# A change to a kernel

A Trainium2 kernel in raw Bass for eight cores. Each change is traced through the code before it is run; then its result is given, and at the end why.

## The kernel

This version passes the check below. Parts that the changes do not touch are left out, as marked.

~~~python
import concourse.bass as bass
from concourse import mybir
from contextlib import ExitStack
F32 = mybir.dt.float32
F16 = mybir.dt.float16
ALU = mybir.AluOpType
ACT = mybir.ActivationFunctionType
AX_X = mybir.AxisListType.X
N, D, H = 1354, 128, 8
P = 128
CORES = 8
C = D * H
HEADS = D // CORES
EXTRA = 96
TILES = -(-N // P)
FULL = N // TILES
ROWS = FULL + 1
LASTROW = FULL * TILES
PADN = TILES * P
ROWPAD = TILES * ROWS
LEADROWS = 11
OUTROWS = 170
MINE = 182
HALF = MINE // 2
BLOCKS = [(0, HALF), (HALF, MINE - 1 - HALF)]
STREAM = (MINE - 1) * D
OBLOCKS = OUTROWS + 1
FIRST_ROWS = 36
STORES = [(0, 0, FIRST_ROWS), (0, FIRST_ROWS, BLOCKS[0][1] - FIRST_ROWS), (1, 0, BLOCKS[1][1])]
Z = 4
ZW = D // Z
LN_EPS = 1e-5
LOWEST = -3e38
MIN_NORM = 1e-15
MAX_NORM = 1.0 - 0.004
ARTANH_CLIP = 1.0 - 2.0 ** -23
ARTANH_MAX_NORM = 3.1063029
SCALE = float(D) ** -0.5
BANK = 512
PAIRS = 512
POOLW_QUIET = 520
EDGES = (0, BANK, N - BANK, N)
EXP_COLS = [(a, b - a) for a, b in zip(EDGES, EDGES[1:])]
SUMW = 339
SUM_COLS = [(c * SUMW, min(SUMW, N - c * SUMW)) for c in range(4)]
SLOTS = 3
LAST_BLOCK, EDGE = divmod(D + (HEADS - 1) * N, D)
LAST_COLS = [(max(0, g * SLOTS * D - EDGE), min(N, (g + 1) * SLOTS * D - EDGE)) for g in range(4)]
LEAST_SUM = 1e-37
EXTRA_TILES = [(0, 5), (5, 10), (10, TILES)]
VROW = H + 1
LEAD = 4
EXPS_AFTER = ((6,), (2, 5, 6))
MAXIMA_AFTER = ((4,), (1, 3, 4))
EXTRA_TURN = 3
K_ROWS = P - 2
WARM = (4, 2, 9, 8, 2, 0, 1)
LAG = 4
QUARTER = BANK // D
ROW_BANKS = [(b, QUARTER * b, min(QUARTER, TILES - QUARTER * b)) for b in range(-(-TILES // QUARTER))]
LAST_LAG = 2
QUIET = (HEADS - 1) * TILES - LEAD
OUT_ROWS = [HALF, LAST_BLOCK - HALF]
def stream_at(h):
    return LEADROWS * D + (h - 1) * N
def queries(h):
    return (0, N) if h else (N - EXTRA, EXTRA)
def order_of_maxima():
    order = [(h, s) for h in range(1, HEADS + 1) for s in range(TILES)]
    return order[:EXTRA_TURN] + [(0, 0)] + order[EXTRA_TURN:]
def max_tiles(h):
    return TILES if h else 1
def weighed_before(h):
    return len(EXTRA_TILES) + (h - 1) * TILES if h else 0
def parts_before(h):
    return len(EXTRA_TILES) + (h - 1) * 2 * TILES if h else 0
def lag_at(g):
    return max(LAST_LAG, LAG - max(0, g - QUIET + 1))
def sums_beside(h, i):
    g = (h - 1) * TILES + i
    return [(1 + n // TILES, n % TILES) for n in range(max(0, g - lag_at(g - 1)), g - lag_at(g) + 1)]
def sums_before(h):
    return 1 + (h - 1) * TILES if h else 0
def build_block(nc, x, x_mine, adj_t, adj_mine, w0_t, bias, carry, wqk, wv, wo, earlier, out):
    ctx = ExitStack()
    with ctx:
        def sb(name, shape, dt=F32):
            return ctx.enter_context(nc.sbuf_tensor(name, shape, dt))
        def ps(name, shape):
            return ctx.enter_context(nc.psum_tensor(name, shape, F32))
        def sem(name):
            return ctx.enter_context(nc.semaphore(name))
        q_split = nc.dram_tensor("q_split", (2 * H, STREAM), F16, kind="Internal").ap()
        k_split = nc.dram_tensor("k_split", (2 * H, STREAM), F16, kind="Internal").ap()
        pair_split = nc.dram_tensor("pair_split", (2 * H, STREAM // 2), F16, kind="Internal").ap()
        v_rows = nc.dram_tensor("v_rows", (STREAM, VROW), F32, kind="Internal").ap()
        o_cols = nc.dram_tensor("o_cols", (VROW, OBLOCKS * D), F32, kind="Internal").ap()
# ... lines 98 to 100 left out
        probs = [ring[:, t * N:(t + 1) * N] for t in range(TILES)]
        probs_extra = probs[TILES - 1][:, 0:TILES * EXTRA].rearrange("p (t u) -> p t u", u=EXTRA)
        ring_at = [0]
        def in_ring(words):
            ring_at[0] += words
            return ring[:, ring_at[0] - words:ring_at[0]]
# ... lines 107 to 115 left out
        stage = []
# ... lines 117 to 138 left out
        carry_sb = sb("carry_sb", [P, 2 * Z])
        v_stage = [sb(f"v_stage{k}", [P, D * VROW]) for k in range(2)]
        adj_max = sb("adj_max", [P, TILES])
        key_top = sb("key_top", [P, TILES], F16)
        top_max = sb("top_max", [P, 1])
        neg_top = sb("neg_top", [P, 1])
        row_max = sb("row_max", [P, TILES])
        top_one = sb("top_one", [1, 1])
        adj_shift = sb("adj_shift", [P, TILES])
        table_scratch = sb("table_scratch", [1, 1])
# ... lines 149 to 154 left out
        diff = [sb(f"diff{b}", [P, PAIRS]) for b in range(2)]
        q_ops = [sb(f"q_ops{b}", [P, PADN], F16) for b in range(3)]
        k_ops = [sb(f"k_ops{b}", [P, PADN], F16) for b in range(3)]
        pair_ops = [sb(f"pair_ops{b}", [K_ROWS, PAIRS], F16) for b in range(3)]
        v_sb = [sb(f"v_sb{b}", [P, TILES * VROW]) for b in range(2)]
        part_max = [sb(f"part_max{b}", [P, TILES, 2]) for b in range(2)]
        neg_max = [sb(f"neg_max{b}", [P, TILES], F16) for b in range(2)]
# ... lines 162 to 171 left out
        t_ps = ps("t_ps", [P, 3, BANK])
# ... lines 173 to 176 left out
        pair_ps = t_ps[:, 0:2, :].rearrange("p b c -> p (b c)")
# ... lines 178 to 181 left out
        x_loaded, w0_loaded, bias_loaded, w_loaded = sem("x_loaded"), sem("w0_loaded"), sem("bias_loaded"), sem("w_loaded")
        adj_loaded = [sem(f"adj_loaded{i}") for i in range(3)]
        adj_mine_loaded, mine_loaded, wo_loaded = sem("adj_mine_loaded"), sem("mine_loaded"), sem("wo_loaded")
        ident_set, pads_zeroed, pads_set, ones_set, o_pads_set = sem("ident_set"), sem("pads_zeroed"), sem("pads_set"), sem("ones_set"), sem("o_pads_set")
        stat_set, dve_step = sem("stat_set"), sem("dve_step")
        stat_ready, stat_done, scaled = sem("stat_ready"), sem("stat_done"), sem("scaled")
        rows_ready, rows_turned, rows_t_ready = sem("rows_ready"), sem("rows_turned"), sem("rows_t_ready")
        own_squared, mine_ready, mine_turned, kept_ready, blocks_ready = sem("own_squared"), sem("mine_ready"), sem("mine_turned"), sem("kept_ready"), sem("blocks_ready")
        w0_ready, mx_ready, mx_squared, dots_ready = sem("w0_ready"), sem("mx_ready"), sem("mx_squared"), sem("dots_ready")
        xt_ready, xt_last, sup_ready, support_ready = sem("xt_ready"), sem("xt_last"), sem("sup_ready"), sem("support_ready")
        adj_max_ready, top_turned, top_found, top_spread, adj_shift_ready = sem("adj_max_ready"), sem("top_turned"), sem("top_found"), sem("top_spread"), sem("adj_shift_ready")
        top_max_ready, key_top_ready, key_top_placed, row_max_ready, wpair_ready, table_loaded, ones_placed = sem("top_max_ready"), sem("key_top_ready"), sem("key_top_placed"), sem("row_max_ready"), sem("wpair_ready"), sem("table_loaded"), sem("ones_placed")
        e_ready = sem("e_ready")
        proj_done, high_done, low_done = sem("proj_done"), sem("high_done"), sem("low_done")
        qk_stored = [sem(f"qk_stored{i}") for i in range(len(STORES))]
        v_stored = [sem(f"v_stored{i}") for i in range(len(STORES))]
        ops_loaded = [sem(f"ops_loaded{b}") for b in range(3)]
        v_loaded = [sem(f"v_loaded{b}") for b in range(2)]
        neg_max_placed = [sem(f"neg_max_placed{b}") for b in range(2)]
        diff_ready, relu_ready = sem("diff_ready"), sem("relu_ready")
        singles_ready, singles_maxed = sem("singles_ready"), sem("singles_maxed")
        evens_ready, pairs_maxed = sem("evens_ready"), sem("pairs_maxed")
        neg_max_ready = sem("neg_max_ready")
        shifted_ready, exp_done = sem("shifted_ready"), sem("exp_done")
# ... lines 206 to 209 left out
        edge_placed, edge_added, last_turned, last_placed = sem("edge_placed"), sem("edge_added"), sem("last_turned"), sem("last_placed")
        o_turned, o_t_low, o_t_high, y_ready, y_added, out_stored = sem("o_turned"), sem("o_t_low"), sem("o_t_high"), sem("y_ready"), sem("y_added"), sem("out_stored")
        block = ctx.enter_context(nc.Block())
        def ops_of(h):
            return 6 * 16 * (h // 3 + 1)
        def placed_of(h):
            return 32 * (h // 2 + 1) - (16 if h % 2 == 0 else 0)
        def stored_of(h):
            return 64 * (h // 2 + 1) - (48 if h % 2 == 0 else 0)
        def after_tile(h, i):
            ahead, s = h + 1 + (i + LEAD) // TILES, (i + LEAD) % TILES
            return (ahead, s) if ahead <= HEADS else None
        def max_ps(m):
            first = m <= TILES
            return max_banks[m % 2 if first else 0], 2 if first or m == TILES + 1 else 1
        def pool_queries(h, i):
            return EDGES[2] if after_tile(h, i) else POOLW_QUIET
        def tile_before(h, i):
            g = (h - 1) * TILES + i - 1
            return (1 + g // TILES, g % TILES) if g >= 0 else None
        def pairs_beside(h, i):
            before = tile_before(h, i)
            return after_tile(*before) if before else None
        def sided_before(h, i):
            return max(0, (h - 1) * TILES + i - QUIET)
        MAXIMA = order_of_maxima()
        TURN = {tile: m for m, tile in enumerate(MAXIMA)}
        FIRST_MAXIMA = MAXIMA[:1 + TILES + LEAD]
        @block.sync
        def _(sp):
# ... lines 240 to 247 left out
            for i, (t0, t1) in enumerate(((0, 4), (4, 8), (8, TILES))):
                sp.dma_start(adj[:, t0:t1, :], adj_t.rearrange("(p t) n -> p t n", t=TILES)[:, t0:t1, :]).then_inc(adj_loaded[i], 16)
            sp.dma_start(wo_sb[:], wo.rearrange("p (h d) -> p h d", h=H)).then_inc(wo_loaded, 16)
            sp.dma_start(earlier_sb[:], earlier).then_inc(wo_loaded, 16)
            def load_operands(h):
                b, first = h % 3, stream_at(h)
                u0, n = queries(h)
                for i in range(2):
                    part = q_split[H * i:H * (i + 1), first + u0:first + u0 + n].unsqueeze(0).to_broadcast([2, H, n])
                    sp.dma_start(q_ops[b][2 * H * i:2 * H * (i + 1), 0:n], part).then_inc(ops_loaded[b], 16)
                for ops, arr, at, n in ((pair_ops[b], pair_split, first // 2, PAIRS), (k_ops[b], k_split, first, N)):
                    for r in (0, 2 * H):
                        sp.dma_start(ops[r:r + 2 * H, 0:n], arr[:, at:at + n]).then_inc(ops_loaded[b], 16)
            def load_v(h):
                b, first = h % 2, stream_at(h)
                src = v_rows[first:first + LASTROW, :].rearrange("(p t) c -> p (t c)", t=TILES)
                sp.dma_start(v_sb[b][0:FULL, :], src).then_inc(v_loaded[b], 16)
                sp.dma_start(v_sb[b][FULL:ROWS, 0:VROW], v_rows[first + LASTROW:first + N, :]).then_inc(v_loaded[b], 16)
            def place_neg_max(h):
                b, q = h % 2, q_ops[h % 3]
                if h:
                    sp.dma_start(q[K_ROWS:K_ROWS + 1, 0:LASTROW], neg_max[b][0:FULL, :]).then_inc(neg_max_placed[b], 16)
                    sp.dma_start(q[K_ROWS:K_ROWS + 1, LASTROW:N], neg_max[b][FULL:ROWS, 0:1]).then_inc(neg_max_placed[b], 16)
                else:
                    sp.dma_start(q[K_ROWS:K_ROWS + 1, 0:EXTRA], neg_max[b][0:EXTRA, 0:1]).then_inc(neg_max_placed[b], 16)
            def store_sums(h):
                b = h % 2
                if h:
                    for c, (c0, w) in enumerate(SUM_COLS):
                        at = D + (h - 1) * N + c0
                        sp.dma_start(o_cols[:, at:at + w], o_sb[32 * c:32 * c + VROW, 0:w]).then_inc(sums_stored[b], 16)
                else:
                    sp.dma_start(o_cols[:, D - EXTRA:D], o_sb[0:VROW, 0:EXTRA]).then_inc(sums_stored[b], 16)
            v_by_row = v_rows.rearrange("(r j) c -> r (j c)", j=D)
            def store_qk(i):
                k, p0, n = STORES[i]
                r0 = BLOCKS[k][0] + p0
                for w, (arr, width) in enumerate(((q_split, D), (k_split, D), (pair_split, D // 2))):
                    sp.wait_ge(low_done, 5 * k + min(2 * w + 2, 5))
                    sp.dma_start(arr[:, r0 * width:(r0 + n) * width].rearrange("r (p j) -> p r j", j=width),
                                 stage[k][w][p0:p0 + n, :, :]).then_inc(qk_stored[i], 16)
            def store_v(i):
                k, p0, n = STORES[i]
                r0 = BLOCKS[k][0] + p0
                sp.wait_ge(high_done, 7 * (k + 1))
                sp.dma_start(v_by_row[r0:r0 + n, :], v_stage[k][p0:p0 + n, :]).then_inc(v_stored[i], 16)
            sp.wait_ge(pads_set, 3)
            for b in range(3):
                sp.dma_start(q_ops[b][K_ROWS + 1:K_ROWS + 2, 0:N], k_ops[b][K_ROWS:K_ROWS + 1, 0:N]).then_inc(ones_placed, 16)
            store_qk(0)
            sp.wait_ge(ones_placed, 3 * 16)
            sp.wait_ge(qk_stored[0], 48)
            load_operands(1)
            load_operands(0)
# ... lines 302 to 306 left out
            for i in (1, 2):
                store_qk(i)
                store_v(i)
            sp.wait_ge(key_top_ready, TILES)
            for b in range(3):
                sp.dma_start(k_ops[b][K_ROWS + 1:K_ROWS + 2, 0:LASTROW], key_top[0:FULL, :]).then_inc(key_top_placed, 16)
                sp.dma_start(k_ops[b][K_ROWS + 1:K_ROWS + 2, LASTROW:N], key_top[FULL:ROWS, 0:1]).then_inc(key_top_placed, 16)
            for h in range(2):
                sp.wait_ge(neg_max_ready, h + 1)
                place_neg_max(h)
            for i in (1, 2):
# ... lines 318 to 350 left out
        def _(pool):
            nc.gpsimd.memset(ident[:], 0.0).then_inc(ident_set, 1)
            pool.wait_ge(ident_set, 1)
            nc.gpsimd.affine_select(out=ident[:], in_=ident[:], compare_op=ALU.not_equal, fill=1.0,
                                    base=0, pattern=[[-1, P]], channel_multiplier=1).then_inc(ident_set, 1)
            pool.wait_ge(ident_set, 2)
            nc.gpsimd.memset(o_rows[0][:], 1.0).then_inc(o_pads_set, 1)
            nc.gpsimd.memset(stat[:], 1.0).then_inc(stat_set, 1)
            for k in range(2):
                nc.gpsimd.memset(v_stage[k][:], 1.0).then_inc(ones_set, 1)
            pool.wait_ge(ones_set, 2)
            nc.gpsimd.memset(ones_row[:], 1.0).then_inc(ones_set, 1)
            pool.wait_ge(ones_set, 3)
            pads = q_ops + k_ops + pair_ops + v_sb + part_max
            for buf in pads:
                nc.gpsimd.memset(buf[:], 0.0).then_inc(pads_zeroed, 1)
            pool.wait_ge(pads_zeroed, len(pads))
            for buf in k_ops:
                nc.gpsimd.memset(buf[3 * P // 4:P, 0:N], 1.0).then_inc(pads_set, 1)
            pool.wait_ge(pads_set, 3)
            nc.gpsimd.memset(o_t[:], 0.0).then_inc(o_pads_set, 1)
            pool.wait_ge(w_loaded, 32)
            nc.gpsimd.tensor_tensor(wpair_sb[:], wqk_sb[:, 1, :, 1::2], wqk_sb[:, 1, :, 0::2], ALU.subtract).then_inc(wpair_ready, 1)
            tt = nc.gpsimd.tensor_tensor
            A = slice(0, ROWS)
            for t in range(TILES):
                pool.wait_ge(adj_max_ready, t + 1)
                nc.gpsimd.tensor_scalar(key_top[A, t:t + 1], adj_max[A, t:t + 1], 2.0 / SCALE, None, ALU.mult).then_inc(key_top_ready, 1)
                pool.wait_ge(key_top_ready, t + 1)
                nc.gpsimd.tensor_scalar(adj_shift[A, t:t + 1], key_top[A, t:t + 1], -SCALE, None, ALU.mult).then_inc(adj_shift_ready, 1)
            pool.wait_ge(e_ready, TILES)
            for h in range(1, HEADS + 1):
                for t in range(TILES):
                    pool.wait_ge(exp_done, parts_before(h) + 2 * t + 1)
                    cols = slice(0, pool_queries(h, t))
                    tt(probs[t][A, cols], probs[t][A, cols], adj[A, t, cols], ALU.mult).then_inc(pool_probs, 1)
        A = slice(0, ROWS)
        M = slice(0, HALF)
        def st(name, n=TILES):
            return stat[A, at_stat[name], 0:n]
        def own(name):
            return own_stat[M, at_own[name], :]
        B = TILES + 1
        def bank_of(k, c):
            return proj_bank[c if k == 0 else c % 4]
        y2 = stat[A, at_stat["x2"], TILES:B]
        k_bias = stat[A, at_stat["a"], TILES:B]
        @block.scalar
        def _(act):
            asked = [0]
            def answer(dst, src, func):
                asked[0] += 1
                act.wait_ge(stat_ready, asked[0])
                nc.scalar.activation(dst, src, func).then_inc(stat_done, 1)
            def load_table(func):
                act.wait_ge(ones_set, 3)
                nc.scalar.activation(table_scratch[:], ones_row[0:1, 0:1], func).then_inc(table_loaded, 1)
            def exp_adj(t):
                act.wait_ge(adj_shift_ready, t + 1)
                nc.scalar.activation(adj[A, t, :], adj[A, t, :], ACT.Exp, bias=adj_shift[A, t:t + 1], scale=2.0).then_inc(e_ready, 1)
# ... lines 411 to 444 left out
            for z in range(1, Z):
                nc.scalar.activation(block_t[:, z, :].rearrange("p (s r) -> p s r", s=2),
                                     s_ps[:, 2, 0:2 * D].rearrange("p (s r) -> p s r", r=D)[:, :, 0:HALF], ACT.Relu,
                                     scale=carry_sb[:, Z + z:Z + z + 1]).then_inc(kept_ready, 1)
            def high_part(k, c):
                n = BLOCKS[k][1]
                act.wait_ge(proj_done, 7 * k + c + 1)
                src = bank_of(k, c)[0:n, :]
                if c < 5:
                    r, w = 4 * (c % 2), c // 2
                    dst = stage[k][w][0:n, r:r + (4 if c < 4 else H), :]
                    src = src.rearrange("p (h j) -> p h j", j=D if c < 4 else D // 2)
                else:
                    dst = v_stage[k][0:n, (c - 5) * 64 * VROW:(c - 4) * 64 * VROW].rearrange("p (j k) -> p j k", k=VROW)[:, :, 0:H]
                    src = src.rearrange("p (j k) -> p j k", k=H)
                nc.scalar.activation(dst, src, ACT.Copy).then_inc(high_done, 1)
            def relu_diff(h, s):
                m = TURN[h, s]
                act.wait_ge(diff_ready, m + 1)
                if m >= 2:
                    act.wait_ge(pairs_maxed, m - 1)
                nc.scalar.activation(diff[m % 2][:], max_ps(m)[0][0], ACT.Relu).then_inc(relu_ready, 1)
            act.wait_ge(ones_set, 2)
            exps = [0]
            def next_exp():
                if exps[0] < TILES:
                    exp_adj(exps[0])
                    exps[0] += 1
# ... lines 473 to 477 left out
            def copy_sums(h):
                act.wait_ge(tile_summed, sums_before(h + 1))
                if h >= 1:
                    act.wait_ge(sums_stored[(h - 1) % 2], stored_of(h - 1))
                nc.scalar.activation(o_sb[:], o_ps[:, 0:SUMW], ACT.Copy).then_inc(sums_copied, 1)
            def copy_turned(i):
                act.wait_ge(o_pads_set, 2)
                act.wait_ge(wo_loaded, 32)
                act.wait_ge(o_turned, i + 1)
                n, at = OUT_ROWS[i], LEADROWS + i * HALF
                nc.scalar.activation(o_t[:, :, at:at + n], turn_ps[:, :, 0:n], ACT.Copy, scale=earlier_sb[:, 1:2]).then_inc(o_t_low, 1)
            for u, (h, s) in enumerate(FIRST_MAXIMA):
# ... lines 490 to 492 left out
                if u == TILES + 1:
                    for i in range(len(STORES)):
                        act.wait_ge(qk_stored[i], 48)
                    for c, (t0, t1) in enumerate(EXTRA_TILES):
                        act.wait_ge(shifted_ready, c + 1)
                        nc.scalar.activation(probs_extra[A, t0:t1, :], t_ps[A, c, 0:(t1 - t0) * EXTRA].rearrange("p (t u) -> p t u", u=EXTRA),
                                             ACT.Exp, scale=SCALE).then_inc(exp_done, 1)
            for h in range(1, HEADS + 1):
                for i in range(TILES):
                    if h >= 2:
                        act.wait_ge(tile_summed, sums_before(h - 1) + i + 1)
                    elif i == TILES - 1:
                        act.wait_ge(tile_summed, 1)
                    if i == (LAG if h < HEADS else LAST_LAG):
                        copy_sums(h - 1)
                    act.wait_ge(shifted_ready, parts_before(h) + 2 * i + 1)
                    nc.scalar.activation(probs[i][A, 0:EDGES[2]], pair_ps[A, 0:EDGES[2]], ACT.Exp, scale=SCALE).then_inc(exp_done, 1)
                    if after_tile(h, i):
                        relu_diff(*after_tile(h, i))
                    act.wait_ge(shifted_ready, parts_before(h) + 2 * i + 2)
                    third = third_ps[(h * TILES + i) % 2][A, 0:EXP_COLS[2][1]]
                    nc.scalar.activation(third, third, ACT.Exp, scale=SCALE).then_inc(exp_done, 1)
                    if (h, i) == (HEADS, 4):
                        copy_turned(0)
            copy_turned(1)
            act.wait_ge(tile_summed, sums_before(HEADS + 1))
            act.wait_ge(edge_added, 1)
            nc.scalar.activation(o_last[:], o_ps[:, 0:SLOTS * D], ACT.Copy).then_inc(sums_copied, 1)
        @block.vector
        def _(dve):
            steps = [0]
            asked = [0]
            def link(ins):
                steps[0] += 1
                ins.then_inc(dve_step, 1)
                dve.wait_ge(dve_step, steps[0])
            def ask(ins):
                asked[0] += 1
                ins.then_inc(stat_ready, 1)
            def answered():
                dve.wait_ge(stat_done, asked[0])
# ... lines 534 to 629 left out
            def adj_maximum(t):
                dve.wait_ge(adj_loaded[t // 4], 16)
                nc.vector.reduce_max(adj_max[A, t:t + 1], adj[A, t, :], AX_X).then_inc(adj_max_ready, 1)
            tiles_maxed = [0]
            def next_maximum():
                if tiles_maxed[0] < TILES:
                    adj_maximum(tiles_maxed[0])
                    tiles_maxed[0] += 1
# ... lines 638 to 685 left out
            def low_part(k, c):
                n = BLOCKS[k][1]
                dve.wait_ge(high_done, 7 * k + c + 1)
                r, rows = 4 * (c % 2), 4 if c < 4 else H
                part = stage[k][c // 2]
                tt(part[0:n, H + r:H + r + rows, :], bank_of(k, c)[0:n, :].rearrange("p (h j) -> p h j", j=D if c < 4 else D // 2),
                   part[0:n, r:r + rows, :], ALU.subtract).then_inc(low_done, 1)
            next_maximum()
            for k in range(2):
                for c in range(5):
# ... lines 696 to 698 left out
            def single_maximum(h, s):
                m = TURN[h, s]
                dve.wait_ge(singles_ready, m + 1)
                nc.vector.reduce_max(part_max[h % 2][:, s, 1:2], max_ps(m)[0][2], AX_X).then_inc(singles_maxed, 1)
            def pair_maximum(h, s):
                m = TURN[h, s]
                dve.wait_ge(evens_ready, m + 1)
                dve.wait_ge(relu_ready, m + 1)
                nc.vector.memset(gate[:, m % 4:m % 4 + 1], 0.0)
                d = diff[m % 2][:]
                nc.vector.tensor_tensor_reduce(out=d, in0=max_ps(m)[0][1], in1=d, scale=1.0, scalar=LOWEST, op0=ALU.add, op1=ALU.max,
                                               accum_out=part_max[h % 2][:, s, 0:1]).then_inc(pairs_maxed, 1)
            def join_parts(h):
                b, n = h % 2, max_tiles(h)
                dve.wait_ge(singles_maxed, TURN[h, n - 1] + 1)
                dve.wait_ge(pairs_maxed, TURN[h, n - 1] + 1)
                if h >= 2:
                    dve.wait_ge(neg_max_placed[b], placed_of(h - 2))
                nc.vector.tensor_reduce(row_max[:, 0:n], part_max[b][:, 0:n, :], AX_X, ALU.max, negate=True).then_inc(row_max_ready, 1)
                dve.wait_ge(row_max_ready, h + 1)
                ts(neg_max[b][:, 0:n], row_max[:, 0:n], neg_top[:], None, ALU.add).then_inc(neg_max_ready, 1)
            def side_product(h, t):
                dve.wait_ge(exp_done, parts_before(h) + 2 * t + 1)
                cols = slice(POOLW_QUIET, N - BANK)
                tt(probs[t][A, cols], probs[t][A, cols], adj[A, t, cols], ALU.mult).then_inc(side_probs, 1)
            def third_product(h, t):
                dve.wait_ge(exp_done, parts_before(h) + 2 * (t + 1))
                c0, w = EXP_COLS[2]
                tt(probs[t][A, c0:c0 + w], third_ps[(h * TILES + t) % 2][A, 0:w], adj[A, t, c0:c0 + w], ALU.mult).then_inc(vec_probs, 1)
# ... lines 728 to 736 left out
            def copy_turned(i):
                dve.wait_ge(o_t_low, i + 1)
                n, at = OUT_ROWS[i], LEADROWS + i * HALF - 1
                stt(out=o_t[:, :, at:at + n], in0=turn_ps[:, :, 0:n], scalar=earlier_sb[:, 0:1], in1=o_t[:, :, at:at + n],
                    op0=ALU.mult, op1=ALU.add).then_inc(o_t_high, 1)
            def add_residual(i):
                dve.wait_ge(y_ready, i + 1)
                tt(y_rows[M, i, :], mine_x[M, i, :], y_ps[i][M, :], ALU.add).then_inc(y_added, 1)
            dve.wait_ge(pads_set, 3)
            for u, (h, s) in enumerate(FIRST_MAXIMA[:1 + TILES]):
                single_maximum(h, s)
                pair_maximum(h, s)
                next_maximum()
                if u == 3:
                    dve.wait_ge(key_top_ready, TILES)
                    nc.vector.reduce_max(top_max[A], key_top[A], AX_X).then_inc(top_max_ready, 1)
                elif u == 5:
                    dve.wait_ge(top_turned, 1)
                    nc.vector.tensor_reduce(top_one[:], adj_ps[0:1, 0:ROWS], AX_X, ALU.max, negate=True).then_inc(top_found, 1)
                elif u == 7:
                    dve.wait_ge(top_spread, 1)
                    link(nc.vector.tensor_copy(neg_top[:], adj_ps[:, P:P + 1]))
                    join_parts(0)
            join_parts(1)
            def first_lead(first, last):
                for h, s in FIRST_MAXIMA[first:last]:
                    single_maximum(h, s)
                    pair_maximum(h, s)
# ... lines 765 to 807 left out
        def _(pe):
            mm = nc.tensor.matmul
            def warm(n):
                for i in range(n):
                    mm(adj_ps, ident[:], o_rows[0][:].rearrange("p c j -> p (c j)")[:, 0:BANK], start=True, stop=True)
# ... lines 813 to 867 left out
                            ins = mm(bank[:, (z % 2) * ZW * H:(z % 2 + 1) * ZW * H], block_t[:, z, r0:r0 + n],
                                     wv_sb[:, z * ZW * H:(z + 1) * ZW * H], start=True, stop=True)
                    ins.then_inc(proj_done, 1)
            def max_queries(h, s):
                return q_ops[h % 3][0:K_ROWS, s::TILES] if h else q_ops[0][0:K_ROWS, 0:P]
            def diff_scores(h, s):
                m = TURN[h, s]
                if s == 0:
                    pe.wait_ge(ops_loaded[h % 3], ops_of(h))
                (diff_ps, _, _), ago = max_ps(m)
                if m >= ago:
                    pe.wait_ge(relu_ready, m - ago + 1)
                else:
                    pe.wait_ge(low_done, 5 * (m + 1))
                    pe.wait_ge(high_done, 7 * (m + 1))
                mm(diff_ps, max_queries(h, s), pair_ops[h % 3][:], start=True, stop=True).then_inc(diff_ready, 1)
            def single_scores(h, s):
                m = TURN[h, s]
                (_, _, single_ps), ago = max_ps(m)
                if m >= ago:
                    pe.wait_ge(singles_maxed, m - ago + 1)
                mm(single_ps, max_queries(h, s), k_ops[h % 3][0:K_ROWS, 2 * PAIRS:N], start=True, stop=True).then_inc(singles_ready, 1)
            def even_scores(h, s):
                m = TURN[h, s]
                (_, even_ps, _), ago = max_ps(m)
                if m >= ago:
                    pe.wait_ge(pairs_maxed, m - ago + 1)
                mm(even_ps, max_queries(h, s), k_ops[h % 3][0:K_ROWS, 0:2 * PAIRS:2], start=True, stop=True).then_inc(evens_ready, 1)
            def shifted_third(h, t, c):
                b = h % 2
                if t == 0 and c == 0:
                    pe.wait_ge(neg_max_placed[b], placed_of(h))
                if c == 0:
                    pe.wait_ge(exp_done, len(EXTRA_TILES) if h == 1 and t == 0 else parts_before(h) + 2 * t - 1)
                elif c == 2 and (h > 1 or t >= 2):
                    pe.wait_ge(vec_probs, weighed_before(h) + t - 1)
                c0, w = EXP_COLS[c]
                bank = third_ps[(h * TILES + t) % 2] if c == 2 else t_ps[:, c, :]
                ins = mm(bank[:, 0:w], k_ops[h % 3][:, t::TILES], q_ops[h % 3][:, c0:c0 + w], start=True, stop=True)
                if c:
                    ins.then_inc(shifted_ready, 1)
            def weighted_sum(h, t):
                b = h % 2
                if t == 0:
                    pe.wait_ge(v_loaded[b], 32 * (h // 2 + 1))
                    pe.wait_ge(sums_copied, h)
                pe.wait_ge(vec_probs, weighed_before(h) + t + 1)
                if not after_tile(h, t):
                    pe.wait_ge(side_probs, sided_before(h, t) + 1)
                pe.wait_ge(pool_probs, (h - 1) * TILES + t + 1)
                cols = [(c0, w, 0) for c0, w in SUM_COLS] if h < HEADS else [(c0, c1 - c0, 0 if c0 else EDGE) for c0, c1 in LAST_COLS]
                for c, (c0, w, at) in enumerate(cols):
                    ins = mm(o_ps[32 * c:32 * c + VROW, at:at + w], v_sb[b][0:ROWS, t * VROW:(t + 1) * VROW],
                             probs[t][0:ROWS, c0:c0 + w], start=t == 0, stop=t == TILES - 1)
                ins.then_inc(tile_summed, 1)
            def extra_scores():
                pe.wait_ge(relu_ready, 1 + TILES)
                pe.wait_ge(singles_maxed, 1 + TILES)
                pe.wait_ge(pairs_maxed, 1 + TILES)
                pe.wait_ge(low_done, 5 * len(BLOCKS))
                pe.wait_ge(high_done, 7 * len(BLOCKS))
                pe.wait_ge(neg_max_placed[0], placed_of(0))
                pe.wait_ge(key_top_placed, 3 * 32)
                for c, (t0, t1) in enumerate(EXTRA_TILES):
                    for t in range(t0, t1):
                        ins = mm(t_ps[:, c, (t - t0) * EXTRA:(t - t0 + 1) * EXTRA], k_ops[0][:, t::TILES], q_ops[0][:, 0:EXTRA],
                                 start=True, stop=True)
                    ins.then_inc(shifted_ready, 1)
            def extra_sum(c):
                if c == 0:
                    pe.wait_ge(v_loaded[0], 32)
                pe.wait_ge(vec_probs, c + 1)
                for t in range(*EXTRA_TILES[c]):
                    ins = mm(o_ps[0:VROW, 0:EXTRA], v_sb[0][0:ROWS, t * VROW:(t + 1) * VROW], probs_extra[0:ROWS, t, :],
                             start=t == 0, stop=t == TILES - 1)
                if c == len(EXTRA_TILES) - 1:
                    ins.then_inc(tile_summed, 1)
# ... lines 945 to 958 left out
                    ins = mm(y_ps[i][0:HALF, :], o_t[:, h, i * HALF:(i + 1) * HALF], wo_sb[:, h, :], start=h == 0, stop=h == H - 1)
                if last == H:
                    ins.then_inc(y_ready, 1)
            for u, (h, s) in enumerate(FIRST_MAXIMA):
                if u == len(FIRST_MAXIMA) - 1:
                    warm(WARM[5])
                    shifted_third(1, 0, 0)
# ... lines 966 to 1014 left out
def kernel(x, adj, L0_gnn_weight, L0_gnn_bias, L1_gnn_Wq, L1_gnn_Wk, L1_gnn_Wv, L1_gnn_Wo):
# ... lines 1016 to 1023 left out
    def by_head(w):
        return np.asarray(w).reshape(D, H, D).transpose(2, 1, 0)
# ... lines 1026 to 1047 left out
    args = [nc.dram_tensor(n, a.shape, F32, kind="ExternalInput").ap() for n, a in in_maps[0].items()]
    out = nc.dram_tensor("out", (OUTROWS, D), F32, kind="ExternalOutput").ap()
# ... lines 1050 to 1054 left out
~~~

## The check

Each version is built for the chip and then run in the instruction-level simulator with its race detector on. The run must end, and the outputs must be finite and agree with the reference within bounds. A version can fail by a data race, a semaphore race, a deadlock, NaN or inf, wrong values, a read of memory that it has not written, or a refusal by the build. The simulator fills memory that was never written with NaN and refuses most reads of bytes that still belong to an earlier tile.

## Change 1, to the kernel above

~~~diff
--- before.py
+++ after.py
@@ -53,7 +53,10 @@
 EXPS_AFTER = ((6,), (2, 5, 6))
 MAXIMA_AFTER = ((4,), (1, 3, 4))
 EXTRA_TURN = 3
-K_ROWS = P - 2
+GROUPS = (0, P // 2)
+SPLIT_ROWS = 4 * H
+MAX_ROWS = SPLIT_ROWS + 1
+SCORE_ROWS = SPLIT_ROWS + 2
 WARM = (4, 2, 9, 8, 2, 0, 1)
 LAG = 4
 QUARTER = BANK // D
@@ -139,10 +142,9 @@
         carry_sb = sb("carry_sb", [P, 2 * Z])
         v_stage = [sb(f"v_stage{k}", [P, D * VROW]) for k in range(2)]
         adj_max = sb("adj_max", [P, TILES])
-        key_top = sb("key_top", [P, TILES], F16)
+        key_bias = sb("key_bias", [P, TILES])
         top_max = sb("top_max", [P, 1])
         neg_top = sb("neg_top", [P, 1])
-        row_max = sb("row_max", [P, TILES])
         top_one = sb("top_one", [1, 1])
         adj_shift = sb("adj_shift", [P, TILES])
         table_scratch = sb("table_scratch", [1, 1])
@@ -155,7 +157,7 @@
         diff = [sb(f"diff{b}", [P, PAIRS]) for b in range(2)]
         q_ops = [sb(f"q_ops{b}", [P, PADN], F16) for b in range(3)]
         k_ops = [sb(f"k_ops{b}", [P, PADN], F16) for b in range(3)]
-        pair_ops = [sb(f"pair_ops{b}", [K_ROWS, PAIRS], F16) for b in range(3)]
+        pair_ops = [sb(f"pair_ops{b}", [MAX_ROWS, PAIRS], F16) for b in range(3)]
         v_sb = [sb(f"v_sb{b}", [P, TILES * VROW]) for b in range(2)]
         part_max = [sb(f"part_max{b}", [P, TILES, 2]) for b in range(2)]
         neg_max = [sb(f"neg_max{b}", [P, TILES], F16) for b in range(2)]
@@ -182,7 +184,7 @@
         x_loaded, w0_loaded, bias_loaded, w_loaded = sem("x_loaded"), sem("w0_loaded"), sem("bias_loaded"), sem("w_loaded")
         adj_loaded = [sem(f"adj_loaded{i}") for i in range(3)]
         adj_mine_loaded, mine_loaded, wo_loaded = sem("adj_mine_loaded"), sem("mine_loaded"), sem("wo_loaded")
-        ident_set, pads_zeroed, pads_set, ones_set, o_pads_set = sem("ident_set"), sem("pads_zeroed"), sem("pads_set"), sem("ones_set"), sem("o_pads_set")
+        ident_set, pads_set, ones_set, o_pads_set = sem("ident_set"), sem("pads_set"), sem("ones_set"), sem("o_pads_set")
         stat_set, dve_step = sem("stat_set"), sem("dve_step")
         stat_ready, stat_done, scaled = sem("stat_ready"), sem("stat_done"), sem("scaled")
         rows_ready, rows_turned, rows_t_ready = sem("rows_ready"), sem("rows_turned"), sem("rows_t_ready")
@@ -190,7 +192,7 @@
         w0_ready, mx_ready, mx_squared, dots_ready = sem("w0_ready"), sem("mx_ready"), sem("mx_squared"), sem("dots_ready")
         xt_ready, xt_last, sup_ready, support_ready = sem("xt_ready"), sem("xt_last"), sem("sup_ready"), sem("support_ready")
         adj_max_ready, top_turned, top_found, top_spread, adj_shift_ready = sem("adj_max_ready"), sem("top_turned"), sem("top_found"), sem("top_spread"), sem("adj_shift_ready")
-        top_max_ready, key_top_ready, key_top_placed, row_max_ready, wpair_ready, table_loaded, ones_placed = sem("top_max_ready"), sem("key_top_ready"), sem("key_top_placed"), sem("row_max_ready"), sem("wpair_ready"), sem("table_loaded"), sem("ones_placed")
+        top_max_ready, key_bias_ready, wpair_ready, table_loaded = sem("top_max_ready"), sem("key_bias_ready"), sem("wpair_ready"), sem("table_loaded")
         e_ready = sem("e_ready")
         proj_done, high_done, low_done = sem("proj_done"), sem("high_done"), sem("low_done")
         qk_stored = [sem(f"qk_stored{i}") for i in range(len(STORES))]
@@ -210,10 +212,11 @@
         edge_placed, edge_added, last_turned, last_placed = sem("edge_placed"), sem("edge_added"), sem("last_turned"), sem("last_placed")
         o_turned, o_t_low, o_t_high, y_ready, y_added, out_stored = sem("o_turned"), sem("o_t_low"), sem("o_t_high"), sem("y_ready"), sem("y_added"), sem("out_stored")
         block = ctx.enter_context(nc.Block())
+        PADS = 3 * (2 + 1 + 2 + 2) + 2 + 4
         def ops_of(h):
-            return 6 * 16 * (h // 3 + 1)
+            return 5 * 16 * (h // 3 + 1)
         def placed_of(h):
-            return 32 * (h // 2 + 1) - (16 if h % 2 == 0 else 0)
+            return 32 * (h // 2 + 1)
         def stored_of(h):
             return 64 * (h // 2 + 1) - (48 if h % 2 == 0 else 0)
         def after_tile(h, i):
@@ -252,12 +255,17 @@
             def load_operands(h):
                 b, first = h % 3, stream_at(h)
                 u0, n = queries(h)
-                for i in range(2):
-                    part = q_split[H * i:H * (i + 1), first + u0:first + u0 + n].unsqueeze(0).to_broadcast([2, H, n])
-                    sp.dma_start(q_ops[b][2 * H * i:2 * H * (i + 1), 0:n], part).then_inc(ops_loaded[b], 16)
-                for ops, arr, at, n in ((pair_ops[b], pair_split, first // 2, PAIRS), (k_ops[b], k_split, first, N)):
-                    for r in (0, 2 * H):
-                        sp.dma_start(ops[r:r + 2 * H, 0:n], arr[:, at:at + n]).then_inc(ops_loaded[b], 16)
+                q_src = q_split[:, first + u0:first + u0 + n].unsqueeze(1).to_broadcast([2 * H, 2, n])
+                pair_src = pair_split.rearrange("(h b) n -> h b n", b=2)[:, :, first // 2:first // 2 + PAIRS]
+                k_src = k_split.rearrange("(h b) n -> h b n", b=2)[:, :, first:first + N]
+                for g in GROUPS:
+                    q_dst = q_ops[b][g:g + SPLIT_ROWS, 0:n].rearrange("(r b) n -> r b n", b=2)
+                    sp.dma_start(q_dst, q_src).then_inc(ops_loaded[b], 16)
+                pair_dst = pair_ops[b][0:SPLIT_ROWS, :].rearrange("(h a b) n -> h a b n", h=H, a=2)
+                sp.dma_start(pair_dst, pair_src.unsqueeze(1).to_broadcast([H, 2, 2, PAIRS])).then_inc(ops_loaded[b], 16)
+                for g in GROUPS:
+                    k_dst = k_ops[b][g:g + SPLIT_ROWS, 0:N].rearrange("(h a b) n -> h a b n", h=H, a=2)
+                    sp.dma_start(k_dst, k_src.unsqueeze(1).to_broadcast([H, 2, 2, N])).then_inc(ops_loaded[b], 16)
             def load_v(h):
                 b, first = h % 2, stream_at(h)
                 src = v_rows[first:first + LASTROW, :].rearrange("(p t) c -> p (t c)", t=TILES)
@@ -265,11 +273,12 @@
                 sp.dma_start(v_sb[b][FULL:ROWS, 0:VROW], v_rows[first + LASTROW:first + N, :]).then_inc(v_loaded[b], 16)
             def place_neg_max(h):
                 b, q = h % 2, q_ops[h % 3]
-                if h:
-                    sp.dma_start(q[K_ROWS:K_ROWS + 1, 0:LASTROW], neg_max[b][0:FULL, :]).then_inc(neg_max_placed[b], 16)
-                    sp.dma_start(q[K_ROWS:K_ROWS + 1, LASTROW:N], neg_max[b][FULL:ROWS, 0:1]).then_inc(neg_max_placed[b], 16)
-                else:
-                    sp.dma_start(q[K_ROWS:K_ROWS + 1, 0:EXTRA], neg_max[b][0:EXTRA, 0:1]).then_inc(neg_max_placed[b], 16)
+                for g in GROUPS:
+                    row = slice(g + MAX_ROWS, g + SCORE_ROWS)
+                    if h:
+                        sp.dma_start(q[row, 0:ROWS * TILES], neg_max[b][0:ROWS, :]).then_inc(neg_max_placed[b], 16)
+                    else:
+                        sp.dma_start(q[row, 0:EXTRA], neg_max[b][0:EXTRA, 0:1]).then_inc(neg_max_placed[b], 16)
             def store_sums(h):
                 b = h % 2
                 if h:
@@ -291,11 +300,7 @@
                 r0 = BLOCKS[k][0] + p0
                 sp.wait_ge(high_done, 7 * (k + 1))
                 sp.dma_start(v_by_row[r0:r0 + n, :], v_stage[k][p0:p0 + n, :]).then_inc(v_stored[i], 16)
-            sp.wait_ge(pads_set, 3)
-            for b in range(3):
-                sp.dma_start(q_ops[b][K_ROWS + 1:K_ROWS + 2, 0:N], k_ops[b][K_ROWS:K_ROWS + 1, 0:N]).then_inc(ones_placed, 16)
             store_qk(0)
-            sp.wait_ge(ones_placed, 3 * 16)
             sp.wait_ge(qk_stored[0], 48)
             load_operands(1)
             load_operands(0)
@@ -307,10 +312,6 @@
             for i in (1, 2):
                 store_qk(i)
                 store_v(i)
-            sp.wait_ge(key_top_ready, TILES)
-            for b in range(3):
-                sp.dma_start(k_ops[b][K_ROWS + 1:K_ROWS + 2, 0:LASTROW], key_top[0:FULL, :]).then_inc(key_top_placed, 16)
-                sp.dma_start(k_ops[b][K_ROWS + 1:K_ROWS + 2, LASTROW:N], key_top[FULL:ROWS, 0:1]).then_inc(key_top_placed, 16)
             for h in range(2):
                 sp.wait_ge(neg_max_ready, h + 1)
                 place_neg_max(h)
@@ -361,13 +362,14 @@
             pool.wait_ge(ones_set, 2)
             nc.gpsimd.memset(ones_row[:], 1.0).then_inc(ones_set, 1)
             pool.wait_ge(ones_set, 3)
-            pads = q_ops + k_ops + pair_ops + v_sb + part_max
-            for buf in pads:
-                nc.gpsimd.memset(buf[:], 0.0).then_inc(pads_zeroed, 1)
-            pool.wait_ge(pads_zeroed, len(pads))
+            pads = [buf[:, N:PADN] for buf in q_ops + k_ops] + [buf[SPLIT_ROWS:MAX_ROWS, :] for buf in pair_ops]
+            pads += [buf[g + SPLIT_ROWS:g + 2 * SPLIT_ROWS, 0:N] for buf in q_ops for g in GROUPS]
+            pads += [q_ops[0][g:g + SPLIT_ROWS, EXTRA:P] for g in GROUPS] + [buf[:] for buf in v_sb + part_max]
+            for part in pads:
+                nc.gpsimd.memset(part, 0.0).then_inc(pads_set, 1)
             for buf in k_ops:
-                nc.gpsimd.memset(buf[3 * P // 4:P, 0:N], 1.0).then_inc(pads_set, 1)
-            pool.wait_ge(pads_set, 3)
+                for g in GROUPS:
+                    nc.gpsimd.memset(buf[g + SPLIT_ROWS:g + 2 * SPLIT_ROWS, 0:N], 1.0).then_inc(pads_set, 1)
             nc.gpsimd.memset(o_t[:], 0.0).then_inc(o_pads_set, 1)
             pool.wait_ge(w_loaded, 32)
             nc.gpsimd.tensor_tensor(wpair_sb[:], wqk_sb[:, 1, :, 1::2], wqk_sb[:, 1, :, 0::2], ALU.subtract).then_inc(wpair_ready, 1)
@@ -375,9 +377,7 @@
             A = slice(0, ROWS)
             for t in range(TILES):
                 pool.wait_ge(adj_max_ready, t + 1)
-                nc.gpsimd.tensor_scalar(key_top[A, t:t + 1], adj_max[A, t:t + 1], 2.0 / SCALE, None, ALU.mult).then_inc(key_top_ready, 1)
-                pool.wait_ge(key_top_ready, t + 1)
-                nc.gpsimd.tensor_scalar(adj_shift[A, t:t + 1], key_top[A, t:t + 1], -SCALE, None, ALU.mult).then_inc(adj_shift_ready, 1)
+                nc.gpsimd.tensor_scalar(adj_shift[A, t:t + 1], adj_max[A, t:t + 1], -2.0, None, ALU.mult).then_inc(adj_shift_ready, 1)
             pool.wait_ge(e_ready, TILES)
             for h in range(1, HEADS + 1):
                 for t in range(TILES):
@@ -452,7 +452,7 @@
                 src = bank_of(k, c)[0:n, :]
                 if c < 5:
                     r, w = 4 * (c % 2), c // 2
-                    dst = stage[k][w][0:n, r:r + (4 if c < 4 else H), :]
+                    dst = stage[k][w][0:n, 2 * r:2 * (r + (4 if c < 4 else H)):2, :]
                     src = src.rearrange("p (h j) -> p h j", j=D if c < 4 else D // 2)
                 else:
                     dst = v_stage[k][0:n, (c - 5) * 64 * VROW:(c - 4) * 64 * VROW].rearrange("p (j k) -> p j k", k=VROW)[:, :, 0:H]
@@ -493,10 +493,13 @@
                 if u == TILES + 1:
                     for i in range(len(STORES)):
                         act.wait_ge(qk_stored[i], 48)
+                    act.wait_ge(key_bias_ready, 1)
                     for c, (t0, t1) in enumerate(EXTRA_TILES):
                         act.wait_ge(shifted_ready, c + 1)
-                        nc.scalar.activation(probs_extra[A, t0:t1, :], t_ps[A, c, 0:(t1 - t0) * EXTRA].rearrange("p (t u) -> p t u", u=EXTRA),
-                                             ACT.Exp, scale=SCALE).then_inc(exp_done, 1)
+                        for t in range(t0, t1):
+                            ins = nc.scalar.activation(probs_extra[A, t, :], t_ps[A, c, (t - t0) * EXTRA:(t - t0 + 1) * EXTRA],
+                                                       ACT.Exp, bias=key_bias[A, t:t + 1], scale=SCALE)
+                        ins.then_inc(exp_done, 1)
             for h in range(1, HEADS + 1):
                 for i in range(TILES):
                     if h >= 2:
@@ -506,12 +509,13 @@
                     if i == (LAG if h < HEADS else LAST_LAG):
                         copy_sums(h - 1)
                     act.wait_ge(shifted_ready, parts_before(h) + 2 * i + 1)
-                    nc.scalar.activation(probs[i][A, 0:EDGES[2]], pair_ps[A, 0:EDGES[2]], ACT.Exp, scale=SCALE).then_inc(exp_done, 1)
+                    nc.scalar.activation(probs[i][A, 0:EDGES[2]], pair_ps[A, 0:EDGES[2]], ACT.Exp,
+                                         bias=key_bias[A, i:i + 1], scale=SCALE).then_inc(exp_done, 1)
                     if after_tile(h, i):
                         relu_diff(*after_tile(h, i))
                     act.wait_ge(shifted_ready, parts_before(h) + 2 * i + 2)
                     third = third_ps[(h * TILES + i) % 2][A, 0:EXP_COLS[2][1]]
-                    nc.scalar.activation(third, third, ACT.Exp, scale=SCALE).then_inc(exp_done, 1)
+                    nc.scalar.activation(third, third, ACT.Exp, bias=key_bias[A, i:i + 1], scale=SCALE).then_inc(exp_done, 1)
                     if (h, i) == (HEADS, 4):
                         copy_turned(0)
             copy_turned(1)
@@ -688,8 +692,8 @@
                 dve.wait_ge(high_done, 7 * k + c + 1)
                 r, rows = 4 * (c % 2), 4 if c < 4 else H
                 part = stage[k][c // 2]
-                tt(part[0:n, H + r:H + r + rows, :], bank_of(k, c)[0:n, :].rearrange("p (h j) -> p h j", j=D if c < 4 else D // 2),
-                   part[0:n, r:r + rows, :], ALU.subtract).then_inc(low_done, 1)
+                tt(part[0:n, 2 * r + 1:2 * (r + rows):2, :], bank_of(k, c)[0:n, :].rearrange("p (h j) -> p h j", j=D if c < 4 else D // 2),
+                   part[0:n, 2 * r:2 * (r + rows):2, :], ALU.subtract).then_inc(low_done, 1)
             next_maximum()
             for k in range(2):
                 for c in range(5):
@@ -714,9 +718,7 @@
                 dve.wait_ge(pairs_maxed, TURN[h, n - 1] + 1)
                 if h >= 2:
                     dve.wait_ge(neg_max_placed[b], placed_of(h - 2))
-                nc.vector.tensor_reduce(row_max[:, 0:n], part_max[b][:, 0:n, :], AX_X, ALU.max, negate=True).then_inc(row_max_ready, 1)
-                dve.wait_ge(row_max_ready, h + 1)
-                ts(neg_max[b][:, 0:n], row_max[:, 0:n], neg_top[:], None, ALU.add).then_inc(neg_max_ready, 1)
+                nc.vector.tensor_reduce(neg_max[b][:, 0:n], part_max[b][:, 0:n, :], AX_X, ALU.max, negate=True).then_inc(neg_max_ready, 1)
             def side_product(h, t):
                 dve.wait_ge(exp_done, parts_before(h) + 2 * t + 1)
                 cols = slice(POOLW_QUIET, N - BANK)
@@ -742,20 +744,20 @@
             def add_residual(i):
                 dve.wait_ge(y_ready, i + 1)
                 tt(y_rows[M, i, :], mine_x[M, i, :], y_ps[i][M, :], ALU.add).then_inc(y_added, 1)
-            dve.wait_ge(pads_set, 3)
             for u, (h, s) in enumerate(FIRST_MAXIMA[:1 + TILES]):
                 single_maximum(h, s)
                 pair_maximum(h, s)
                 next_maximum()
                 if u == 3:
-                    dve.wait_ge(key_top_ready, TILES)
-                    nc.vector.reduce_max(top_max[A], key_top[A], AX_X).then_inc(top_max_ready, 1)
+                    dve.wait_ge(adj_max_ready, TILES)
+                    nc.vector.reduce_max(top_max[A], adj_max[A], AX_X).then_inc(top_max_ready, 1)
                 elif u == 5:
                     dve.wait_ge(top_turned, 1)
                     nc.vector.tensor_reduce(top_one[:], adj_ps[0:1, 0:ROWS], AX_X, ALU.max, negate=True).then_inc(top_found, 1)
                 elif u == 7:
                     dve.wait_ge(top_spread, 1)
                     link(nc.vector.tensor_copy(neg_top[:], adj_ps[:, P:P + 1]))
+                    ts(key_bias[A], adj_max[A], neg_top[A], 2.0, ALU.add, ALU.mult).then_inc(key_bias_ready, 1)
                     join_parts(0)
             join_parts(1)
             def first_lead(first, last):
@@ -868,8 +870,9 @@
                             ins = mm(bank[:, (z % 2) * ZW * H:(z % 2 + 1) * ZW * H], block_t[:, z, r0:r0 + n],
                                      wv_sb[:, z * ZW * H:(z + 1) * ZW * H], start=True, stop=True)
                     ins.then_inc(proj_done, 1)
-            def max_queries(h, s):
-                return q_ops[h % 3][0:K_ROWS, s::TILES] if h else q_ops[0][0:K_ROWS, 0:P]
+            def max_queries(h, s, g):
+                rows = slice(g, g + MAX_ROWS)
+                return q_ops[h % 3][rows, s::TILES] if h else q_ops[0][rows, 0:P]
             def diff_scores(h, s):
                 m = TURN[h, s]
                 if s == 0:
@@ -880,19 +883,20 @@
                 else:
                     pe.wait_ge(low_done, 5 * (m + 1))
                     pe.wait_ge(high_done, 7 * (m + 1))
-                mm(diff_ps, max_queries(h, s), pair_ops[h % 3][:], start=True, stop=True).then_inc(diff_ready, 1)
+                mm(diff_ps, max_queries(h, s, GROUPS[0]), pair_ops[h % 3][:], start=True, stop=True).then_inc(diff_ready, 1)
             def single_scores(h, s):
                 m = TURN[h, s]
                 (_, _, single_ps), ago = max_ps(m)
                 if m >= ago:
                     pe.wait_ge(singles_maxed, m - ago + 1)
-                mm(single_ps, max_queries(h, s), k_ops[h % 3][0:K_ROWS, 2 * PAIRS:N], start=True, stop=True).then_inc(singles_ready, 1)
+                mm(single_ps, max_queries(h, s, GROUPS[0]), k_ops[h % 3][0:MAX_ROWS, 2 * PAIRS:N], start=True, stop=True).then_inc(singles_ready, 1)
             def even_scores(h, s):
                 m = TURN[h, s]
                 (_, even_ps, _), ago = max_ps(m)
                 if m >= ago:
                     pe.wait_ge(pairs_maxed, m - ago + 1)
-                mm(even_ps, max_queries(h, s), k_ops[h % 3][0:K_ROWS, 0:2 * PAIRS:2], start=True, stop=True).then_inc(evens_ready, 1)
+                g = GROUPS[1]
+                mm(even_ps, max_queries(h, s, g), k_ops[h % 3][g:g + MAX_ROWS, 0:2 * PAIRS:2], start=True, stop=True).then_inc(evens_ready, 1)
             def shifted_third(h, t, c):
                 b = h % 2
                 if t == 0 and c == 0:
@@ -903,7 +907,8 @@
                     pe.wait_ge(vec_probs, weighed_before(h) + t - 1)
                 c0, w = EXP_COLS[c]
                 bank = third_ps[(h * TILES + t) % 2] if c == 2 else t_ps[:, c, :]
-                ins = mm(bank[:, 0:w], k_ops[h % 3][:, t::TILES], q_ops[h % 3][:, c0:c0 + w], start=True, stop=True)
+                rows = slice(GROUPS[c > 0], GROUPS[c > 0] + SCORE_ROWS)
+                ins = mm(bank[:, 0:w], k_ops[h % 3][rows, t::TILES], q_ops[h % 3][rows, c0:c0 + w], start=True, stop=True)
                 if c:
                     ins.then_inc(shifted_ready, 1)
             def weighted_sum(h, t):
@@ -927,10 +932,9 @@
                 pe.wait_ge(low_done, 5 * len(BLOCKS))
                 pe.wait_ge(high_done, 7 * len(BLOCKS))
                 pe.wait_ge(neg_max_placed[0], placed_of(0))
-                pe.wait_ge(key_top_placed, 3 * 32)
                 for c, (t0, t1) in enumerate(EXTRA_TILES):
                     for t in range(t0, t1):
-                        ins = mm(t_ps[:, c, (t - t0) * EXTRA:(t - t0 + 1) * EXTRA], k_ops[0][:, t::TILES], q_ops[0][:, 0:EXTRA],
+                        ins = mm(t_ps[:, c, (t - t0) * EXTRA:(t - t0 + 1) * EXTRA], k_ops[0][0:SCORE_ROWS, t::TILES], q_ops[0][0:SCORE_ROWS, 0:EXTRA],
                                  start=True, stop=True)
                     ins.then_inc(shifted_ready, 1)
             def extra_sum(c):
@@ -959,6 +963,7 @@
                     ins = mm(y_ps[i][0:HALF, :], o_t[:, h, i * HALF:(i + 1) * HALF], wo_sb[:, h, :], start=h == 0, stop=h == H - 1)
                 if last == H:
                     ins.then_inc(y_ready, 1)
+            pe.wait_ge(pads_set, PADS)
             for u, (h, s) in enumerate(FIRST_MAXIMA):
                 if u == len(FIRST_MAXIMA) - 1:
                     warm(WARM[5])
~~~

### Trace

1. Diff in order.
- Constants: `K_ROWS` goes; `GROUPS` = (0, 64), `SPLIT_ROWS` = 32, `MAX_ROWS` = 33, `SCORE_ROWS` = 34.
- Buffers: `key_top` and `row_max` go, `key_bias` [128, 11] fp32 arrives, `pair_ops` shrinks to 33 rows.
- Semaphores: `pads_zeroed`, `key_top_ready`, `key_top_placed`, `row_max_ready`, `ones_placed` go; `key_bias_ready` arrives. `PADS`, `ops_of`, `placed_of` change.
- SP: operand loads write two partition groups; neg_max goes to rows 33 and 97; the ones and key_top DMAs and the `pads_set` wait go.
- Pool: partial memsets; `adj_shift` comes straight from `adj_max`.
- ACT: stage rows interleave; exponentials take a bias, and extra exponentials run per tile.
- DVE: low parts interleave, `neg_max` is one reduction, `key_bias` is computed, a `pads_set` wait goes.
- PE: 33 or 34 row operands at 0 or 64; `pads_set` wait added.

2. Numbers: TILES = 11, FULL = 123, ROWS = 124, LASTROW = 1353, PADN = 1408. Memsets incrementing `pads_set`: 6 column tails, 3 pair rows, 6 q row blocks, 2 for `q_ops[0]`, 4 for v_sb and part_max, 6 for k ones: 27. `PADS` = 3*7+2+4 = 27. Equal.

3. Do the memsets overlap each other, now that no wait separates zeros from ones? q and k tails are columns 1354:1408. q zeros and k ones are rows 32:64 and 96:128, columns 0:1354. The extra block is `q_ops[0]` rows 0:32 and 64:96, columns 96:128. All are disjoint.

4. Do operand loads race with them? Loads write rows 0:32 and 64:96, columns 0:n. For h=0, n = 96, so columns 96:128 stay with the memset. For h=1 the buffer is `q_ops[1]`, with no such block. `pair_ops` loads rows 0:32, memset row 32. Disjoint. The later h=3 load covers columns 96:128 of `q_ops[0]`; it must follow use of h=0 by PE, which comes after `pe.wait_ge(pads_set, PADS)`. Its own gate is in left-out lines.

5. `v_sb` is zeroed whole, and SP lost its pad wait. Where `load_v` is first called is left out. If it follows `neg_max_ready`, that chain runs through PE and `pads_set`. If earlier, `wpair_ready` is issued on Pool after all memsets, and the pair projection feeds `high_done` and `low_done`. The Trainium skill's GPSIMD page says completion needs all eight cores, and each core serves its instructions in turn, so a completed `wpair` operation implies completed memsets. The PE wait on `wpair_ready` is in left-out lines; no printed race remains.

6. part_max: DVE writes only after `singles_ready` or `evens_ready`, and PE increments those after 27 pads. The removed DVE wait is covered transitively.

7. Stage layout. High c=1: r=4, rows `8:16:2` (8,10,12,14); low `9:16:2` (9,11,13,15). c=4: r=0, high `0:16:2`, low `1:16:2`. High is row 2h and low 2h+1 in the split arrays; the counts 4, 4 and 8 match the sources.

8. Loads. q row 4h+2a+b takes q_split row 2h+a; k and pair take row 2h+b. The four high/low products appear once per head row, 32 in all. DMAs: 2+1+2 = 5, so `ops_of(0)` = 80 and `ops_of(3)` = 160. Correct.

9. The destination views `"(r b) n -> r b n"` and `"(h a b) n -> h a b n"` put partition steps in later dims. The Trainium skill's DMA page warns that a later dim stepping partitions is mis-addressed when it reaches the DGE in that form. Here the steps are [2 rows,16],[1 row,2] and [4,8],[2,2],[1,2], each a nested run that collapses to one dim of 32 consecutive partitions, unlike the page's `p k f` transposition. Whether the builder collapses it is not printed. This stays an open risk, not a finding.

10. Row 32/96: q is 0 and k is 1, product 0; pair is 0 and 0. Row 33/97: k is 1, q is neg_max. Max matmuls read 33 rows, so they never touch row 33. Columns of k past 1354 are zero, including row 33.

11. neg_max placement: source [124, 11] is 1364 elements, destination 1364 of 1408 columns. Source elements past query 1353 come from zero q columns, hence finite, and scores read only columns below 1354. h=0 moves 96. Two DMAs each: `placed_of(0)` = 32, `placed_of(1)` = 32, `placed_of(2)` = 64. The WAR wait in `join_parts(2)` at 32 is correct. The memset of row 33 precedes the DMA through `pads_set`, PE, DVE, `neg_max_ready`.

12. Algebra: previously SCALE*(s - max) + 2(adj_max - top), with fp16 rounding. Now `key_bias` = (adj_max + neg_top)*2 supplies the second term; `adj_shift` = -2*adj_max. The product is exp(2adj - 2top) times the score term. The layouts agree: output partition p for tile t is key 11p+t, as in `adj_max[p, t]`. Padded keys give exp(bias), finite, against zero v rows.

13. `key_bias` order: DVE waits `adj_max_ready` 11 at u=3. The old wait on 11 `key_top_ready` already required those same 11, so no self-deadlock. `link` completes `neg_top` at u=7 before `ts` reads it. ACT waits `key_bias_ready` at u=12, which covers later heads. A pointer scalar plus an immediate is legal on VectorE.

14. PE tiles: 33 or 34 rows from 0 or 64 fit a 64-row tile. Could two row tiles write one bank together? `shifted_third` c=0 (rows 0) writes t_ps bank 0, c=1 (rows 64) bank 1, c=2 a third bank. diff and even use separate full banks. Reuse waits on the readers, such as `exp_done` and `pairs_maxed`; extra scores precede c=0 by `exp_done` 3.

15. c=0 has no increment, and ACT reads 842 columns after c=1, narrower at 330. The skill's TensorE page says matmuls complete in program order even across concurrent tiles, so c=1's increment covers c=0.

16. Extra exponentials: 5+5+1 instructions, the last of each group increments; ACT is strict FIFO, so counts 1, 2, 3 are kept and `parts_before` stays valid.

17. Forecast: no printed count, order or value fault was found. The riskiest new access is the PE read of partly padded q/k rows, closed by `pe.wait_ge(pads_set, PADS)` with 27 increments. The residual risk is the split-partition DMA destination of step 9, which would give wrong values or a refusal if left uncollapsed. A pass is expected.

Verdict before the run: it passes the check (chance of passing: 70 in 100).

### Result

The version was refused by the build.

~~~text
AssertionError: Cannot rearrange SBTensorHandle or PSumTensorHandle across different partitions
  line 1055, in kernel: build_block(nc, *args, out)
  line 241, in build_block: @block.sync
  line 305, in _: load_operands(1)
  line 262, in load_operands: q_dst = q_ops[b][g:g + SPLIT_ROWS, 0:n].rearrange("(r b) n -> r b n", b=2)
~~~

## Trying a fix

The message refuses an SBUF `rearrange` across partitions, at line 262: `q_dst` splits the partitions of `q_ops`. Step 9 left this open. The change added the same slip to `pair_dst` and `k_dst`. The repair needs plain 32-row destinations, with the repetition in the DRAM source; the earlier kernel already filled 16 rows from a `[2, H, n]` source. With q and k both interleaved, one of them needs a four-dimensional source, `[H, 2, 2, n]`, which is likely harder to lower. Keeping only q in blocks, `q_split` row 8a+h, avoids it. Operand row 16a+2h+b then takes q row 8a+h, each row repeated twice, and k or pair row 2h+b, the whole set repeated twice. All four products remain, and a load remains five DMAs.

~~~diff
--- before.py
+++ after.py
@@ -257,14 +257,11 @@
                 u0, n = queries(h)
                 q_src = q_split[:, first + u0:first + u0 + n].unsqueeze(1).to_broadcast([2 * H, 2, n])
-                pair_src = pair_split.rearrange("(h b) n -> h b n", b=2)[:, :, first // 2:first // 2 + PAIRS]
-                k_src = k_split.rearrange("(h b) n -> h b n", b=2)[:, :, first:first + N]
+                pair_src = pair_split[:, first // 2:first // 2 + PAIRS].unsqueeze(0).to_broadcast([2, 2 * H, PAIRS])
+                k_src = k_split[:, first:first + N].unsqueeze(0).to_broadcast([2, 2 * H, N])
                 for g in GROUPS:
-                    q_dst = q_ops[b][g:g + SPLIT_ROWS, 0:n].rearrange("(r b) n -> r b n", b=2)
-                    sp.dma_start(q_dst, q_src).then_inc(ops_loaded[b], 16)
-                pair_dst = pair_ops[b][0:SPLIT_ROWS, :].rearrange("(h a b) n -> h a b n", h=H, a=2)
-                sp.dma_start(pair_dst, pair_src.unsqueeze(1).to_broadcast([H, 2, 2, PAIRS])).then_inc(ops_loaded[b], 16)
+                    sp.dma_start(q_ops[b][g:g + SPLIT_ROWS, 0:n], q_src).then_inc(ops_loaded[b], 16)
+                sp.dma_start(pair_ops[b][0:SPLIT_ROWS, :], pair_src).then_inc(ops_loaded[b], 16)
                 for g in GROUPS:
-                    k_dst = k_ops[b][g:g + SPLIT_ROWS, 0:N].rearrange("(h a b) n -> h a b n", h=H, a=2)
-                    sp.dma_start(k_dst, k_src.unsqueeze(1).to_broadcast([H, 2, 2, N])).then_inc(ops_loaded[b], 16)
+                    sp.dma_start(k_ops[b][g:g + SPLIT_ROWS, 0:N], k_src).then_inc(ops_loaded[b], 16)
             def load_v(h):
                 b, first = h % 2, stream_at(h)
@@ -453,5 +450,6 @@
                 if c < 5:
                     r, w = 4 * (c % 2), c // 2
-                    dst = stage[k][w][0:n, 2 * r:2 * (r + (4 if c < 4 else H)):2, :]
+                    rows = slice(2 * r, 2 * (r + (4 if c < 4 else H)), 2) if w else slice(r, r + 4)
+                    dst = stage[k][w][0:n, rows, :]
                     src = src.rearrange("p (h j) -> p h j", j=D if c < 4 else D // 2)
                 else:
@@ -693,6 +691,10 @@
                 r, rows = 4 * (c % 2), 4 if c < 4 else H
                 part = stage[k][c // 2]
-                tt(part[0:n, 2 * r + 1:2 * (r + rows):2, :], bank_of(k, c)[0:n, :].rearrange("p (h j) -> p h j", j=D if c < 4 else D // 2),
-                   part[0:n, 2 * r:2 * (r + rows):2, :], ALU.subtract).then_inc(low_done, 1)
+                if c < 2:
+                    high, low = slice(r, r + rows), slice(H + r, H + r + rows)
+                else:
+                    high, low = slice(2 * r, 2 * (r + rows), 2), slice(2 * r + 1, 2 * (r + rows), 2)
+                tt(part[0:n, low, :], bank_of(k, c)[0:n, :].rearrange("p (h j) -> p h j", j=D if c < 4 else D // 2),
+                   part[0:n, high, :], ALU.subtract).then_inc(low_done, 1)
             next_maximum()
             for k in range(2):
~~~

No SBUF operand load rearranges partitions any more, and each source has three dimensions. `ops_of` stays at 80 for the first load, and the memset regions stay disjoint. The new risk is a mismatch between the q order and the k order; 16a+2h+b pairs every high and low part of one head row. The refusal came before most of the block was built, so a fault in the pads, the bias or the left-out gates could still appear. Chance of passing: 73 in 100.

The patched version failed with a data race.

~~~text
RaceCondition: Serialization hazard (Pool instruction with Q7 core 2 writing SBUF partitions 32-47 then Pool instruction with Q7 core 0 writing SBUF partitions 32-47): the earlier instruction is Pool instruction #18 and engine Pool is only synchronized with Pool instructions through #12 when the current instruction issues; two Q7 cores both reading, or both writing, the same 16 SBUF partitions at the same time can corrupt data and hang the Pool engine (seen on trn2 hardware). Make the Pool engine wait for the earlier instruction's completion before it issues the current one.
Earlier instruction:
I-407 :  PL Memset out=[dt.float16@k_ops2_set+1354:[[1408, 128], [1, 54]]] mode=Const constant=0  update:S[pads_set]++1
Current instruction:
I-408 :  PL Memset out=[dt.float16@pair_ops0_set+16384:[[512, 1], [1, 512]]] mode=Const constant=0  update:S[pads_set]++1
~~~

### A second try, on top of the first

The SBUF rearrange fault is gone; the build now ends and a second fault shows. The detector names a Pool pair: I-407, the zeroing of columns 1354:1408 of `k_ops[2]`, starts at partition 0, so core 2 writes partitions 32-47. I-408, the memset of `pair_ops[0]` row 32, starts at partition 32, so core 0 writes there. Pool is synchronized only through instruction 12, while I-407 is 18. The change removed the waits on `pads_zeroed` and on `pads_set` while mixing starts 0, 32, 64 and 96. The same slip recurs at the q blocks, before `v_sb`, and from the k ones at 32 and 96 to `o_t`. Each memset must complete before a next one with another start. One loop that waits after each of the 27 covers every such place.

~~~diff
--- before.py
+++ after.py
@@ -363,9 +363,9 @@
             pads += [buf[g + SPLIT_ROWS:g + 2 * SPLIT_ROWS, 0:N] for buf in q_ops for g in GROUPS]
             pads += [q_ops[0][g:g + SPLIT_ROWS, EXTRA:P] for g in GROUPS] + [buf[:] for buf in v_sb + part_max]
-            for part in pads:
-                nc.gpsimd.memset(part, 0.0).then_inc(pads_set, 1)
-            for buf in k_ops:
-                for g in GROUPS:
-                    nc.gpsimd.memset(buf[g + SPLIT_ROWS:g + 2 * SPLIT_ROWS, 0:N], 1.0).then_inc(pads_set, 1)
+            fills = [(part, 0.0) for part in pads]
+            fills += [(buf[g + SPLIT_ROWS:g + 2 * SPLIT_ROWS, 0:N], 1.0) for buf in k_ops for g in GROUPS]
+            for i, (part, value) in enumerate(fills):
+                nc.gpsimd.memset(part, value).then_inc(pads_set, 1)
+                pool.wait_ge(pads_set, i + 1)
             nc.gpsimd.memset(o_t[:], 0.0).then_inc(o_pads_set, 1)
             pool.wait_ge(w_loaded, 32)
~~~

Pool itself makes all 27 increments, so each wait follows the increment it needs and cannot deadlock; `PADS` remains 27. No two fills, nor the last fill and `o_t`, can then overlap on different cores. The waits also order every fill before `wpair_ready`. What remains is the untested part: the values of the new row layout, the bias, and orderings in left-out lines such as the first `load_v`. Chance of passing: 77 in 100.

The patched version passed the check.

The run confirms both repairs against the check; the patched version was not run on a chip. The patch cures both faults, but "Each memset must complete before a next one with another start" is too wide: fills at 32 and 96 cover 32 rows each and share no partition. Waiting after every fill, even between equal starts, orders more than the hazard needs. That q alone had to leave the interleaving was not tested.

## Why change 1 failed

An SBUF or PSUM handle cannot be rearranged across partitions, even where the rows it names are consecutive; the first message gives this rule. Before the change the operand destinations were plain row slices, and the repetition stood on the DRAM side or in separate DMAs.

The second run showed another fault of the same change. In a Pool compute instruction the Q7 cores are counted from the operand's start partition, so a fill from partition 0 and one from partition 32 give the same 16 partitions to different cores. Two cores writing those partitions at once is a hazard even where the columns, or the tensors, are disjoint. The GPSIMD page of the Trainium skill says that consecutive Pool instructions are no barrier between cores.

Before the change every zero fill started at partition 0, and `pool.wait_ge(pads_zeroed, len(pads))` stood between them and the ones at partition 96. A further wait, on `pads_set`, stood before `o_t`.

On a chip. The build refuses this version, so no program exists and nothing reaches a chip.

The trace in hindsight. Step 9 reached the right lines and worked out the steps correctly, then argued that a nested run "collapses to one dim of 32 consecutive partitions". The refusal falls on the `rearrange` call itself, before any pattern could be merged. The step left the matter open, and step 17 still forecast a pass.

The printed code gave a warning. Its SBUF and PSUM rearrangements keep `p` alone and split or merge free dimensions, as in `"p (h j) -> p h j"`, while the partition-like splits are made on DRAM tensors, as in `v_rows[first:first + LASTROW, :].rearrange("(p t) c -> p (t c)", t=TILES)`.

Step 3 missed the second fault. It asked whether the memsets overlap now that no wait separates them, and answered by bytes: "All are disjoint". For Pool the question is also which core writes which 16 partitions. The column tails start at 0 and the pair rows at 32, and both reach partition 32. Nor are all the fills disjoint from the partitions of `v_sb`, `part_max` and `o_t`, which start at 0. So "no printed race remains" in step 5 is false, and so is the claim of step 17 that no printed order fault was found: the fills and the missing waits are all in the diff.

The recounted numbers hold: 27 pads, 5 operand DMAs, 1364 elements and 11 extra exponentials.

To carry over. When a change reshapes the destination of a DMA in raw Bass, check whether `rearrange` splits the partition dimension of an SBUF or PSUM slice; the build refuses it even where the rows are consecutive. Where the repeat moves to the DRAM side, recheck which rows meet in the matmul and the semaphore total. When a change drops waits between Pool instructions, compare their start partitions as well as their bytes: different starts over the same 16 partitions, both reading or both writing, need a wait or an explicit drain.
